# A change to a kernel

A Trainium2 kernel in raw Bass. Each change is traced through the code before it is run; then its result is given, and at the end why.

## The inputs

From the reference program:

~~~python
kernel_name = 'mk_early_fusion_d1_tok_img256_r4_36b31c'
~~~

The reference program's inputs, by name, type and shape:

~~~text
x: float32 [64, 64, 64, 64]
txt: float32 [64, 128, 64]
L0_tok_ln_q_w: float32 [64]
L0_tok_ln_q_b: float32 [64]
L0_tok_Wq: float32 [64, 64]
L0_tok_ln_kv_w: float32 [64]
L0_tok_ln_kv_b: float32 [64]
L0_tok_Wkv: float32 [128, 64]
L0_tok_proj_w: float32 [64, 64]
L0_tok_proj_b: float32 [64]
L0_attn_gamma: float32 [64]
L0_attn_beta: float32 [64]
L0_attn_Wq: float32 [64, 256]
L0_attn_Wk: float32 [64, 256]
L0_attn_Wv: float32 [64, 256]
L0_attn_Wg: float32 [64, 256]
L0_attn_bg: float32 [256]
L0_attn_Wo: float32 [256, 64]
L0_attn_bo: float32 [64]
L0_ffn_route_id: int32 [64]
L0_ffn_Wi: float32 [128, 64]
L0_ffn_bi: float32 [128]
L0_ffn_Wr: float32 [2, 16, 128, 128]
L0_ffn_br: float32 [2, 16, 128]
L0_ffn_Ws: float32 [2, 1, 128, 128]
L0_ffn_bs: float32 [2, 1, 128]
L0_ffn_Wo: float32 [64, 128]
L0_ffn_bo: float32 [64]
~~~

## The kernel

This version passes the check below. Parts that the changes do not touch are left out, as marked.

~~~python
from contextlib import ExitStack
import numpy as np
import concourse.bass as bass
from concourse import mybir
ALU = mybir.AluOpType
ACT = mybir.ActivationFunctionType
AX = mybir.AxisListType.X
F32 = mybir.dt.float32
F16 = mybir.dt.float16
I32 = mybir.dt.int32
P = 128
EPS = 1e-5
def wait(eng, semaphore, value):
    if isinstance(value, int) and value <= 0:
        return
    eng.wait_ge(semaphore, value)
def spread(ap, axis, count):
    ap = ap.unsqueeze(axis)
    shape = list(ap.shape)
    shape[axis] = count
    return ap.to_broadcast(shape)
# ... lines 22 to 26 left out
class Memory:
    def __init__(self, nc, stack, prefix=""):
        self.nc, self.stack, self.prefix = nc, stack, prefix
    def sb(self, name, shape, dtype=F32):
        return self.stack.enter_context(self.nc.sbuf_tensor(self.prefix + name, shape, dtype))
    def ps(self, name, shape, dtype=F32):
        return self.stack.enter_context(self.nc.psum_tensor(self.prefix + name, shape, dtype))
    def sem(self, name):
        return self.stack.enter_context(self.nc.semaphore(self.prefix + name))
def setup_weights(nc, m, w, k):
    with ExitStack() as stack:
        t = Memory(nc, stack)
        C = 64
        wkv = t.sb("wkv", [P, C])
        wv = t.sb("wv", [C, C])
# ... lines 42 to 62 left out
        bank = [t.ps(f"sbank{i}", [P, 512]) for i in range(2)]
        loaded, zeroed, made = t.sem("loaded"), t.sem("zeroed"), t.sem("made")
        vec, product, moved = t.sem("vec"), t.sem("product"), t.sem("moved")
        n_loads = [0]
        with nc.Block() as block:
            @block.sync
            def _(sp):
# ... lines 70 to 95 left out
                    load(bss[16 * n:16 * n + 16, :], w["ffn_bs"][n, 0].partition_broadcast(16))
                load(wo_nat[:], w["ffn_Wo"])
                load(k.bi[:], w["ffn_bi"].unsqueeze(1))
                load(k.route[:], w["ffn_route_id"].unsqueeze(0))
# ... lines 100 to 106 stand in the diff
                pool.wait_ge(zeroed, len(clear))
                pool.affine_select(out=k.ident[:], in_=k.ident[:], compare_op=ALU.not_equal, fill=1.0,
                                   base=0, pattern=[[-1, P]], channel_multiplier=1).then_inc(made, 1)
                pool.wait_ge(made, 1)
                pool.tensor_copy(k.ident16[:], k.ident[:]).then_inc(made, 1)
            steps = [0]
            @block.vector
            def _(dve):
                def step(instruction):
                    steps[0] += 1
                    instruction.then_inc(vec, 1)
                    dve.wait_ge(vec, steps[0])
# ... lines 119 to 125 stand in the diff
                step(dve.tensor_scalar(wkv_sum[:], wkv_sum[:], -1.0 / C, None, ALU.mult))
                for d in range(2):
                    step(dve.tensor_scalar(wkv2[:, d, :], wkv[:], wkv_sum[:, 0:1], None, ALU.add))
                step(dve.tensor_tensor(wvb[:], wv[:], kvb_row[:], ALU.mult))
                step(dve.tensor_reduce(vbias[:], wvb[:], AX, ALU.add))
                step(dve.tensor_scalar(vbias_cols[:], ones[:], vbias[:, 0:1], None, ALU.mult))
                step(dve.tensor_scalar(qkvg_s[:], qkvg[:].rearrange("p a b -> p (a b)"), 64.0, None, ALU.mult))
# ... lines 133 to 145 left out
                def copy(n, dst, src, scale=1.0):
                    dve.wait_ge(product, n + 1)
                    dve.tensor_scalar(dst, src, scale, None, ALU.mult).then_inc(moved, 1)
                def halves(n, dst, src_of, scale=1.0):
                    dve.wait_ge(product, n + 1)
                    dve.tensor_scalar(dst[0:64, 0:64], src_of(0), scale, None, ALU.mult)
                    dve.tensor_scalar(dst[64:128, 64:128], src_of(1), scale, None, ALU.mult).then_inc(moved, 1)
# ... lines 153 to 167 left out
                dve.tensor_scalar(wi_s[:], bank[1][:, 0:128], 64.0, None, ALU.mult).then_inc(moved, 1)
# ... lines 169 to 176 left out
            def _(pe):
# ... lines 178 to 185 left out
                pe.transpose(start()[:, 0:128], wkv2[:].rearrange("p a b -> p (a b)"), k.ident[:]).then_inc(product, 1)
                for src in (wq2, proj2, proj2):
                    pe.transpose(start()[:, 0:64], src[:].rearrange("p a b -> p (a b)"),
                                 k.ident[0:64, 0:64]).then_inc(product, 1)
# ... lines 190 to 192 left out
                pe.transpose(start()[:, 0:128], wi[:].rearrange("p a b -> p (a b)"), k.ident[:]).then_inc(product, 1)
                pe.transpose(start()[:, 0:64], wo_nat[:], k.ident[0:64, 0:64]).then_inc(product, 1)
                pe.transpose(start()[:, 0:32], brs[:], k.ident[0:32, 0:32]).then_inc(product, 1)
                for e in range(32):
                    pe.transpose(start()[:, 0:128], wr[:, e, :], k.ident[:]).then_inc(product, 1)
def local_attention(nc, x, k):
    PAIRS, RING = 32, 4
    NEWTON = 3
    ROOTING = 3 * NEWTON + 2
    with ExitStack() as stack:
        t = Memory(nc, stack)
# ... lines 204 to 215 stand in the diff
        logit = [t.sb(f"logit{i}", [P, 256]) for i in range(2)]
        expo = [t.sb(f"expo{i}", [P, 256]) for i in range(2)]
        top = t.sb("top", [P, 16])
        weight = t.sb("weight", [P, 256])
        denom = t.sb("denom", [P, 16])
        inv = [t.sb(f"inv{i}", [P, 16]) for i in range(2)]
        wv = [t.sb(f"wv{i}", [P, 16, P]) for i in range(2)]
        agg = [t.sb(f"agg{i}", [P, P]) for i in range(2)]
        agg_n, aggT = t.sb("agg_n", [P, P]), t.sb("aggT", [P, P])
        k_bank = [t.ps(f"k_bank{i}", [P, 4, P]) for i in range(2)]
        v_bank = [t.ps(f"v_bank{i}", [P, 4, P]) for i in range(2)]
# ... lines 227 to 235 stand in the diff
        top_ready, shifted, exp_ready = t.sem("top_ready"), t.sem("shifted"), t.sem("exp_ready")
        weight_ready, denom_ready, inv_ready = t.sem("weight_ready"), t.sem("denom_ready"), t.sem("inv_ready")
        v_mm, wv_done, agg_part, agg_ready = t.sem("v_mm"), t.sem("wv_done"), t.sem("agg_part"), t.sem("agg_ready")
        agg_n_ready, agg_turned, aggT_ready = t.sem("agg_n_ready"), t.sem("agg_turned"), t.sem("aggT_ready")
        proj_mm, h_ready = t.sem("proj_mm"), t.sem("h_ready")
        def over_pairs(eng, first, body, tail):
# ... lines 242 to 244 left out
            with eng.Fori(1, PAIRS // RING - 1) as g:
# ... lines 246 to 250 left out
        def known(r, least, most):
            return not isinstance(r, int) or least <= r <= most
        with nc.Block() as block:
            @block.sync
            def _(sp):
                def load(r, slot):
                    if known(r, RING, PAIRS):
                        sp.wait_ge(feat_turned, r - 1)
# ... lines 259 to 269 left out
            def _(pool):
                def features(r, slot, half):
                    u = 2 * r + half
                    loaded(pool, r, slot)
                    xp = x_pair[slot][:, :, 512 * half:512 * half + 512]
                    wait(pool, feat_done, u)
                    pool.tensor_tensor(f1[:], xp[:, 0, :], xp[:, 1, :], ALU.add).then_inc(feat_part, 1)
                    for i in (2, 3):
                        pool.wait_ge(feat_part, 4 * u + i - 1)
                        pool.tensor_tensor(f1[:], f1[:], xp[:, i, :], ALU.add).then_inc(feat_part, 1)
                    pool.wait_ge(feat_part, 4 * u + 3)
                    f = f1[:].rearrange("p (t j) -> p t j", j=4)
                    pool.tensor_tensor(f2[:], f[:, :, 0:2], f[:, :, 2:4], ALU.add).then_inc(feat_part, 1)
                    pool.wait_ge(feat_part, 4 * u + 4)
                    wait(pool, feat_turned, r - 1)
                    pool.tensor_tensor(feat_ch[slot % 2][:, half, :], f2[:, :, 0], f2[:, :, 1], ALU.add).then_inc(feat_done, 1)
                def sum_pixels(u, par):
                    wait(pool, wv_done, 4 * u + 4)
                    w = wv[par]
                    for n, half in enumerate((8, 4, 2)):
                        pool.tensor_tensor(w[:, 0:half], w[:, 0:half], w[:, half:2 * half], ALU.add).then_inc(agg_part, 1)
                        pool.wait_ge(agg_part, 3 * u + n + 1)
                    wait(pool, agg_n_ready, u - 1)
                    pool.tensor_tensor(agg[par][:], w[:, 0], w[:, 1], ALU.add).then_inc(agg_ready, 1)
                def first():
                    for r in range(2):
                        for half in range(2):
# ... lines 297 to 322 stand in the diff
                    act.wait_ge(shifted, u + 1)
                    act.activation(expo[par][:], logit[par][:], ACT.Exp).then_inc(exp_ready, 1)
# ... lines 325 to 346 stand in the diff
            @block.tensor
            def _(pe):
                def turn_pixels(r, slot, half, i):
# ... lines 350 to 365 stand in the diff
                    for half in range(2):
                        last = pe.transpose(q_bank[:, 256 + P * half:256 + P * half + P],
                                            q_hat[:, P * half:P * half + P], k.ident[:])
                    last.then_inc(q_turned, 1)
                def queries(r, slot):
                    pe.wait_ge(q_hatT_ready, r + 1)
                    for half in range(2):
                        last = pe.matmul(q_bank[:, P * half:P * half + P], q_hatT[:, P * half:P * half + P],
                                         k.w_q[:], start=True, stop=True)
                    last.then_inc(q_mm, 1)
                def project_pixels(u, slot, half, i, banks, weights, done, used):
                    wait(pe, used, 4 * u + i - 1)
                    pixels = x_pair[slot][:, i, 512 * half:512 * half + 512].rearrange("p (t j) -> p j t", j=4)
                    for j in range(4):
                        last = pe.matmul(banks[i % 2][:, j, :], pixels[:, j, :], weights[:], start=True, stop=True)
                    last.then_inc(done, 1)
                def keys(u, slot, half, i):
                    project_pixels(u, slot, half, i, k_bank, k.w_k, k_mm, kq_done)
                def values(u, slot, half, i):
                    project_pixels(u, slot, half, i, v_bank, k.w_v, v_mm, wv_done)
                def turn(u):
                    pe.wait_ge(agg_n_ready, u + 1)
                    wait(pe, h_ready, u)
                    pe.transpose(a_bank[:, 0:P], agg_n[:], k.ident[:]).then_inc(agg_turned, 1)
                def project(u):
                    pe.wait_ge(aggT_ready, u + 1)
                    pe.matmul(a_bank[:, P:2 * P], aggT[:], k.w_proj[:], start=True, stop=True).then_inc(proj_mm, 1)
                def first():
                    for half in range(2):
# ... lines 395 to 425 stand in the diff
                    for u in (2 * PAIRS - 2, 2 * PAIRS - 1):
                        turn(u)
                        project(u)
# ... lines 429 to 458 stand in the diff
                                           ALU.mult, ALU.add))
                    out = rstd[slot % 2][:].rearrange("p g m -> p (g m)")
                    for turn in range(NEWTON):
                        step(dve.scalar_tensor_tensor(out=half_sq[:], in0=root[:], scalar=-0.5, in1=root[:],
                                                      op0=ALU.mult, op1=ALU.mult))
                        step(dve.tensor_tensor(half_sq[:], half_sq[:], var[:], ALU.mult))
                        if turn == NEWTON - 1:
                            wait(dve, wv_done, 8 * (r - 1))
                            dve.scalar_tensor_tensor(out=out, in0=half_sq[:], scalar=1.5, in1=root[:],
                                                     op0=ALU.add, op1=ALU.mult).then_inc(rstd_ready, 1)
                        else:
# ... lines 470 to 501 stand in the diff
                    dve.tensor_tensor(logit[par][:].rearrange("p (a h) -> p a h", h=8),
                                      logit[par][:].rearrange("p (a h) -> p a h", h=8),
                                      spread(rs, 2, 8), ALU.mult).then_inc(logits_ready, 1)
                    dve.wait_ge(logits_ready, u + 1)
                    dve.tensor_reduce(top[:], logit[par][:].rearrange("p (n g) -> p g n", g=16), AX, ALU.max).then_inc(top_ready, 1)
                    dve.wait_ge(top_ready, u + 1)
# ... lines 508 to 531 stand in the diff
                    wait(dve, agg_turned, u)
                    dve.tensor_tensor(agg_n[:].rearrange("p (g d) -> p g d", d=8),
                                      agg[half][:].rearrange("p (g d) -> p g d", d=8),
                                      spread(inv[half][:], 2, 8), ALU.mult).then_inc(agg_n_ready, 1)
                def finish(u, r, slot, half):
                    dve.wait_ge(proj_mm, u + 1)
                    dve.wait_ge(feat_c_ready, r + 1)
                    dve.tensor_tensor(k.h_tok[:, bass.ds(2 * r, 2), half, :],
                                      a_bank[:, P:2 * P].rearrange("p (m c) -> p m c", m=2),
# ... lines 541 to 572 stand in the diff
                over_pairs(dve, first, body, tail)
def centred_and_scaled(t, name, groups):
    return dict(sum=t.sb(name + "_sum", [P, groups]), cent=t.sb(name + "_cent", [P, groups, 64]),
                sq=t.sb(name + "_sq", [P, groups, 64]), var=t.sb(name + "_var", [P, groups]),
                split=[t.sb(f"{name}_split{i}", [P, groups, 2, 64], F16) for i in range(2)])
def normalise_and_turn(nc, source_of, target_of, chunks, groups, var_scale, var_add, k, affine):
    banks = groups // 8
    with ExitStack() as stack:
        t = Memory(nc, stack, "attn_" if affine else "ffn_")
        b = centred_and_scaled(t, "norm", groups)
        bank = [t.ps(f"turn{i}", [P, 8, P], F16) for i in range(2 * banks)]
        summed, centred, squared, varied = t.sem("summed"), t.sem("centred"), t.sem("squared"), t.sem("varied")
        var_added, rooted, scaled = t.sem("var_added"), t.sem("rooted"), t.sem("scaled")
        split_hi, split_ready, turned, moved = t.sem("split_hi"), t.sem("split_ready"), t.sem("turned"), t.sem("moved")
# ... lines 587 to 593 left out
        with nc.Block() as block:
            @block.vector
            def _(dve):
                def body(n, par):
                    h = source_of(n)
                    dve.tensor_reduce(b["sum"][:], h, AX, ALU.add).then_inc(summed, 1)
                    dve.wait_ge(summed, n + 1)
                    wait(dve, squared, n)
                    dve.scalar_tensor_tensor(out=b["cent"][:], in0=spread(b["sum"][:], 2, 64), scalar=-1.0 / 64,
                                             in1=h, op0=ALU.mult, op1=ALU.add).then_inc(centred, 1)
                    dve.wait_ge(squared, n + 1)
                    wait(dve, rooted, n)
                    dve.tensor_reduce(b["var"][:], b["sq"][:], AX, ALU.add).then_inc(varied, 1)
                    dve.wait_ge(varied, n + 1)
                    dve.tensor_scalar(b["var"][:], b["var"][:], var_scale, var_add, ALU.mult, ALU.add).then_inc(var_added, 1)
                    dve.wait_ge(rooted, n + 1)
                    dve.tensor_tensor(b["cent"][:], b["cent"][:], spread(b["var"][:], 2, 64), ALU.mult).then_inc(scaled, 1)
                    dve.wait_ge(scaled, passes * n + 1)
                    if affine:
                        dve.tensor_tensor(b["cent"][:], b["cent"][:], spread(k.gamma_row[:], 1, groups), ALU.mult).then_inc(scaled, 1)
                        dve.wait_ge(scaled, passes * n + 2)
                        dve.tensor_tensor(b["cent"][:], b["cent"][:], spread(k.beta_row[:], 1, groups), ALU.add).then_inc(scaled, 1)
# ... lines 616 to 626 left out
                    pool.tensor_tensor(b["var"][:], b["var"][:], minus_half(k, [P, groups]), ALU.pow).then_inc(rooted, 1)
# ... lines 628 to 654 left out
def tied_scores(nc, zT, h_half, h_source, k):
    with ExitStack() as stack:
        t = Memory(nc, stack)
        qk = [t.sb(f"qk{i}", [P, 2, 2, 64, 32]) for i in range(2)]
        score, top, denom, inv = t.sb("score", [P, 4, 64]), t.sb("stop", [P, 4]), t.sb("sdenom", [P, 4]), t.sb("sinv", [P, 4])
        att2 = t.sb("att2", [P, 4, 64, 2])
        bank = [t.ps(f"qk_bank{i}", [P, 4, 2, 2, 32]) for i in range(4)]
# ... lines 662 to 674 left out
        with nc.Block() as block:
# ... lines 676 to 680 left out
            def _(pe):
                def project(u, g, j):
                    for s in range(64):
                        a = s // 4
                        if s % 4 == 0:
                            n = 16 * u + a - 4
                            wait(pe, moved_a if a % 2 == 0 else moved_v, n // 2 + 1 if n >= 0 else 0)
                        for part in range(2):
                            last = pe.matmul(bank[a % 4][:, s % 4].rearrange("p k h c -> p (k h c)"),
                                             zT[:, s, P * j:P * j + P], k.w_qk[:, part, P * g:P * g + P],
                                             start=(part == 0), stop=(part == 1))
                        if s % 4 == 3:
                            last.then_inc(projected, 1)
# ... lines 694 to 718 left out
            def _(dve):
# ... lines 720 to 723 left out
                scale = 32 ** -0.5 * 384 ** -0.5
# ... lines 725 to 746 left out
def tied_output(nc, zT, h_half, k):
    CH, CHUNKS = 8, 24
    with ExitStack() as stack:
# ... lines 750 to 759 left out
        mixed, gated_ready, turned, moved = t.sem("mixed"), t.sem("gated_ready"), t.sem("turned"), t.sem("moved")
# ... lines 761 to 772 left out
        with nc.Block() as block:
            @block.tensor
            def _(pe):
                def project(n, par):
                    for i in range(CH):
                        wait(pe, v_ready, CH * n + i - 1)
                        wait(pe, gate_raw, CH * n + i - 1)
                        for part in range(2):
                            last = pe.matmul(vg_bank[i % 2][:], zcols[:, n * CH + i, :], k.w_vg[:, part],
                                             start=(part == 0), stop=(part == 1))
                        last.then_inc(vg_mm, 1)
# ... lines 784 to 792 left out
                def turn(n, par):
                    pe.wait_ge(gated_ready, 4 * n + 4)
                    for a in range(4):
                        wait(pe, moved, 4 * n + a - 1)
                        for i in range(2):
                            for half in range(2):
                                last = pe.transpose(t_bank[a % 2][:, 2 * i + half],
                                                    gated[par][:, 2 * a + i, P * half:P * half + P], k.ident[:])
                        last.then_inc(turned, 1)
                        if a:
                            output(n, a - 1)
                    output(n, 3)
# ... lines 805 to 820 left out
            def _(act):
                def values(n, par):
                    wait(act, mixed, 4 * (n - 2) + 4)
                    for i in range(CH):
                        act.wait_ge(vg_mm, CH * n + i + 1)
                        act.activation(v[par][:, i], vg_bank[i % 2][:, 0:256], ACT.Copy, scale=1.0 / 64).then_inc(v_ready, 1)
# ... lines 827 to 841 left out
            def _(dve):
# ... lines 843 to 849 left out
                def multiply(n, par):
                    dve.wait_ge(gate_ready, n + 1)
                    wait(dve, turned, 4 * (n - 2) + 4)
                    for a in range(4):
                        dve.wait_ge(mixed, 4 * n + a + 1)
                        view = "p i (h c) -> p h i c"
                        dve.tensor_tensor(gated[par][:, :, 64 * a:64 * a + 64].rearrange(view, h=2), o_bank[a % 2][:],
                                          gate[par][:, :, 64 * a:64 * a + 64].rearrange(view, h=2), ALU.mult).then_inc(gated_ready, 1)
                def add(n):
# ... lines 859 to 868 left out
def feed_forward(nc, zT, h_dram, out, k):
    B, L, RING = 64, 384, 4
    with ExitStack() as stack:
# ... lines 872 to 876 left out
        bank = [[t.ps(f"ff_bank{n}_{i}", [P, 512]) for i in range(2)] for n in range(4)]
# ... lines 878 to 895 left out
        with nc.Block() as block:
# ... lines 897 to 948 left out
            def _(act):
                def relu_of(n, b, slot):
# ... lines 951 to 953 left out
                    bias = k.bi[:, 0:1] if n == 0 else w_sel[slot][:, n - 1, P:P + 1]
                    act.activation(hid[n][par][:], bank[n][par][:, 0:L], ACT.Relu, bias=bias,
                                   scale=1.0 / 64 if n == 0 else 1.0).then_inc(relu[n], 1)
# ... lines 957 to 962 left out
            def _(dve):
                def hidden(b, slot):
# ... lines 965 to 967 left out
                    dve.tensor_scalar(hid[1][par][:], bank[1][par][:, 0:L], w_sel[slot][:, 0, P:P + 1], 0.0,
                                      ALU.add, ALU.max).then_inc(relu[1], 1)
                def finish(b, slot):
                    dve.wait_ge(res_ready[slot], count(16, b, slot))
                    dve.tensor_tensor(res[slot][:], res[slot][:], spread(k.ffn_bo_row[:], 1, 3), ALU.add).then_inc(res_biased, 1)
                    dve.wait_ge(res_biased, b + 1)
                    dve.wait_ge(mm[3], b + 1)
                    if inside(b - RING):
                        dve.wait_ge(stored[slot], count(16, b, slot) - 16)
                    dve.tensor_tensor(final[slot][:], bank[3][slot % 2][:, 0:192].rearrange("p (j c) -> p j c", j=3),
                                      res[slot][:], ALU.add).then_inc(final_ready, 1)
                def body(b, slot):
                    for n, step in ((3, finish), (1, hidden)):
                        if inside(b - n):
                            step(b - n, (slot - n) % RING)
                over_rows(dve, body, 3)
class Kept:
    def __init__(self, m):
# ... lines 986 to 992 stand in the diff
        self.gamma_row, self.beta_row = sb("gamma_row", [P, 64]), sb("beta_row", [P, 64])
        self.attn_bo_row, self.ffn_bo_row = sb("attn_bo_row", [P, 64]), sb("ffn_bo_row", [P, 64])
        self.bg_row, self.attn_wo = sb("bg_row", [P, 256]), sb("attn_wo", [P, 2, 64])
        self.w_qk, self.w_vg = sb("w_qk", [P, 2, 512], F16), sb("w_vg", [P, 2, 512], F16)
# ... lines 997 to 999 left out
def early_fusion(nc, x, w, out):
    B, L, C = 64, 384, 64
    h_dram = nc.dram_tensor("h_scratch", (B, L, C), F32, kind="Internal").ap()
    h2_dram = nc.dram_tensor("h2_scratch", (B, L, C), F32, kind="Internal").ap()
# ... lines 1004 to 1039 left out
def kernel(**inputs):
# ... lines 1041 to 1043 left out
    arrays, weights = {}, {}
# ... lines 1045 to 1053 left out
~~~

## The check

Each version is built for the chip and then run in the instruction-level simulator with its race detector on. The run must end, and the outputs must be finite and agree with the reference within bounds. A version can fail by a data race, a semaphore race, a deadlock, NaN or inf, wrong values, a read of memory that it has not written, or a refusal by the build. The simulator fills memory that was never written with NaN and refuses most reads of bytes that still belong to an earlier tile.

## Change 1, to the kernel above

~~~diff
--- before.py
+++ after.py
@@ -100,7 +100,7 @@
                 load(k.h_tok[:, :, 2, :], w["txt"].rearrange("b t c -> t b c"))
             @block.gpsimd
             def _(pool):
-                clear = [(k.ident, 0.0), (k.parity, 0.0), (k.stat_sel, 0.0), (k.w_k, 0.0), (k.w_v, 0.0),
+                clear = [(k.ident, 0.0), (k.parity, 0.0), (k.centre, 0.0), (k.w_k, 0.0), (k.w_v, 0.0),
                          (k.w_q, 0.0), (k.w_proj, 0.0), (ones, 1.0), (k.half, -0.5)]
                 for tile, value in clear:
                     pool.memset(tile[:], value).then_inc(zeroed, 1)
@@ -119,7 +119,8 @@
                 dve.wait_ge(loaded, n_loads[0])
                 dve.wait_ge(made, 2)
                 for img in range(2):
-                    step(dve.memset(k.stat_sel[64 * img:64 * img + 64, 30 + img:31 + img], 1.0 / C))
+                    step(dve.memset(k.centre[64 * img:64 * img + 64, 64 * img:64 * img + 64], -1.0 / C))
+                step(dve.tensor_tensor(k.centre[:], k.centre[:], k.ident[:], ALU.add))
                 step(dve.tensor_reduce(k.parity[:], k.ident[:].rearrange("p (t a) -> p a t", a=2), AX, ALU.add))
                 step(dve.tensor_tensor(wkv[:], wkv[:], kvw_row[:], ALU.mult))
                 step(dve.tensor_reduce(wkv_sum[:], wkv[:], AX, ALU.add))
@@ -204,12 +205,12 @@
         x_pair = [t.sb(f"x_pair{i}", [P, 4, 1024]) for i in range(RING)]
         f1, f2 = t.sb("f1", [P, 512]), t.sb("f2", [P, P, 2])
         feat_ch = [t.sb(f"feat_ch{i}", [P, 2, P]) for i in range(2)]
-        stats, var = t.sb("stats", [P, 34, 2, 3]), t.sb("var", [P, 68])
+        squares, var = t.sb("squares", [P, 34, 2]), t.sb("var", [P, 68])
+        mean_sq = t.sb("mean_sq", [P, 4, 64])
         root, half_sq = t.sb("root", [P, 68]), t.sb("half_sq", [P, 68])
         rstd = [t.sb(f"rstd{i}", [P, 34, 2]) for i in range(2)]
         feat = [t.sb(f"feat{i}", [P, 256]) for i in range(2)]
         feat_c = [t.sb(f"feat_c{i}", [P, 256]) for i in range(2)]
-        q_cent = t.sb("q_cent", [P, 256])
         q_hat, q_hatT = t.sb("q_hat", [P, 256]), t.sb("q_hatT", [P, 256])
         q = [t.sb(f"q{i}", [P, 2, P]) for i in range(2)]
         kq = t.sb("kq", [P, 16, P])
@@ -227,9 +228,9 @@
         x_bank = [t.ps(f"x_bank{i}", [P, 4, 2, 64]) for i in range(2)]
         q_bank, a_bank = t.ps("q_bank", [P, 512]), t.ps("a_bank", [P, 512])
         x_loaded = [t.sem(f"x_loaded{i}") for i in range(RING)]
-        feat_part, feat_done, x_turned, stats_done = t.sem("feat_part"), t.sem("feat_done"), t.sem("x_turned"), t.sem("stats_done")
-        feat_turned, feat_ready, feat_stats = t.sem("feat_turned"), t.sem("feat_ready"), t.sem("feat_stats")
-        q_centred, rooting, rstd_ready = t.sem("q_centred"), t.sem("rooting"), t.sem("rstd_ready")
+        feat_part, feat_done, x_turned, squared = t.sem("feat_part"), t.sem("feat_done"), t.sem("x_turned"), t.sem("squared")
+        feat_turned, feat_ready, feat_squared = t.sem("feat_turned"), t.sem("feat_ready"), t.sem("feat_squared")
+        rooting, rstd_ready = t.sem("rooting"), t.sem("rstd_ready")
         q_hat_ready, q_turned, q_hatT_ready = t.sem("q_hat_ready"), t.sem("q_turned"), t.sem("q_hatT_ready")
         q_mm, q_ready, feat_c_ready = t.sem("q_mm"), t.sem("q_ready"), t.sem("feat_c_ready")
         k_mm, kq_done, logits_raw, logits_ready = t.sem("k_mm"), t.sem("kq_done"), t.sem("logits_raw"), t.sem("logits_ready")
@@ -297,26 +298,41 @@
                             features(r, r, half)
                 def body(r, slot):
                     more = known(r, 0, PAIRS - 3)
+                    if more:
+                        features(r + 2, (slot + 2) % RING, 0)
                     if known(r, 1, PAIRS):
                         sum_pixels(2 * r - 1, 1)
                     if more:
-                        features(r + 2, (slot + 2) % RING, 0)
+                        features(r + 2, (slot + 2) % RING, 1)
                     sum_pixels(2 * r, 0)
-                    if more:
-                        features(r + 2, (slot + 2) % RING, 1)
                 over_pairs(pool, first, body, lambda: sum_pixels(2 * PAIRS - 1, 1))
             @block.scalar
             def _(act):
                 def copy(dst, src, after, count, done, scale=1.0):
                     act.wait_ge(after, count)
                     act.activation(dst, src, ACT.Copy, scale=scale).then_inc(done, 1)
-                def prepare_a(r, slot):
+                def square_pixels(r, half, i):
+                    step = 8 * r + 4 * half + i
+                    act.wait_ge(x_turned, step + 1)
+                    if half == 0 and i == 0:
+                        wait(act, rooting, ROOTING * (r - 1) + 1)
+                    for j in range(4):
+                        for img in range(2):
+                            group = 16 * half + 4 * i + j
+                            act.activation(x_bank[i % 2][:, j, img], x_bank[i % 2][:, j, img], ACT.Square,
+                                           accum_out=squares[:, group, img:img + 1]).then_inc(squared, 1)
+                def patch_means(r, slot):
                     wait(act, feat_c_ready, r - 1)
                     copy(feat[slot % 2][:], q_bank[:, 0:256], feat_turned, r + 1, feat_ready, 1.0 / 16)
-                def prepare_b(r, slot):
+                    wait(act, feat_squared, 4 * r)
+                    for n in range(4):
+                        act.activation(mean_sq[:, n], a_bank[:, 256 + 64 * n:320 + 64 * n], ACT.Square, scale=1.0 / 16,
+                                       accum_out=squares[:, 32 + n // 2, n % 2:n % 2 + 1]).then_inc(feat_squared, 1)
+                def affine_means(r):
                     act.wait_ge(q_turned, r + 1)
                     act.activation(q_hatT[:], q_bank[:, 256:512], ACT.Identity, bias=k.lnq_b[:, 0:1],
                                    scale=k.lnq_w[:, 0:1]).then_inc(q_hatT_ready, 1)
+                def move_queries(r, slot):
                     wait(act, kq_done, 8 * (r - 2) + 8)
                     copy(q[slot % 2][:].rearrange("p a b -> p (a b)"), q_bank[:, 0:256], q_mm, r + 1, q_ready)
                 def exponential(u, par):
@@ -325,22 +341,31 @@
                 def turned(u):
                     copy(aggT[:], a_bank[:, 0:128], agg_turned, u + 1, aggT_ready)
                 def first():
-                    prepare_a(0, 0)
-                    prepare_b(0, 0)
+                    for half in range(2):
+                        for i in range(4):
+                            square_pixels(0, half, i)
+                    patch_means(0, 0)
                 def body(r, slot):
                     more = known(r, 0, PAIRS - 2)
-                    nxt = (slot + 1) % RING
-                    exponential(2 * r, 0)
-                    if known(r, 1, PAIRS):
-                        turned(2 * r - 2)
-                    if more:
-                        prepare_a(r + 1, nxt)
-                    exponential(2 * r + 1, 1)
-                    if known(r, 1, PAIRS):
-                        turned(2 * r - 1)
-                    if more:
-                        prepare_b(r + 1, nxt)
+                    before = known(r, 1, PAIRS)
+                    for half in range(2):
+                        u = 2 * r + half
+                        for i in range(4):
+                            if i == 2:
+                                if half == 0:
+                                    affine_means(r)
+                                if half or before:
+                                    exponential(u - 1, 1 - half)
+                                if half == 0:
+                                    move_queries(r, slot)
+                            if more:
+                                square_pixels(r + 1, half, i)
+                        if before:
+                            turned(u - 2)
+                        if more and half == 0:
+                            patch_means(r + 1, (slot + 1) % RING)
                 def tail():
+                    exponential(2 * PAIRS - 1, 1)
                     turned(2 * PAIRS - 2)
                     turned(2 * PAIRS - 1)
                 over_pairs(act, first, body, tail)
@@ -350,16 +375,21 @@
                     step = 8 * r + 4 * half + i
                     if half == 0 and i == 0:
                         loaded(pe, r, slot)
-                    wait(pe, stats_done, 4 * step - 4)
+                    wait(pe, squared, 8 * step - 8)
                     pixels = x_pair[slot][:, i, 512 * half:512 * half + 512].rearrange("p (t j) -> p j t", j=4)
                     for j in range(4):
-                        last = pe.transpose(x_bank[i % 2][:, j].rearrange("p m c -> p (m c)"), pixels[:, j, :], k.ident[:])
+                        last = pe.matmul(x_bank[i % 2][:, j].rearrange("p m c -> p (m c)"), pixels[:, j, :], k.centre[:],
+                                         start=True, stop=True)
                     last.then_inc(x_turned, 1)
                 def prepare_a(r, slot):
                     pe.wait_ge(feat_done, 2 * r + 2)
                     wait(pe, q_ready, r)
                     for half in range(2):
-                        last = pe.transpose(q_bank[:, P * half:P * half + P], feat_ch[slot % 2][:, half, :], k.ident[:])
+                        pe.transpose(q_bank[:, P * half:P * half + P], feat_ch[slot % 2][:, half, :], k.ident[:])
+                    wait(pe, q_hat_ready, r)
+                    for half in range(2):
+                        last = pe.matmul(a_bank[:, 256 + P * half:256 + P * half + P], feat_ch[slot % 2][:, half, :],
+                                         k.centre[:], start=True, stop=True)
                     last.then_inc(feat_turned, 1)
                 def prepare_b(r, slot):
                     pe.wait_ge(q_hat_ready, r + 1)
@@ -395,31 +425,28 @@
                         for i in range(4):
                             turn_pixels(0, 0, half, i)
                     prepare_a(0, 0)
-                    prepare_b(0, 0)
-                    queries(0, 0)
                 def body(r, slot):
                     more, nxt, prev = known(r, 0, PAIRS - 2), (slot + 1) % RING, (slot - 1) % RING
                     before = known(r, 1, PAIRS)
                     for half in range(2):
+                        u = 2 * r + half
+                        place = (u - 1, slot, 0) if half else (u - 1, prev, 1)
                         for i in range(4):
-                            keys(2 * r + half, slot, half, i)
+                            if half == 0 and i == 2:
+                                prepare_b(r, slot)
                             if more:
                                 turn_pixels(r + 1, nxt, half, i)
-                        place = (2 * r, slot, 0) if half else (2 * r - 1, prev, 1)
-                        if half or before:
-                            values(*place, 0)
-                            values(*place, 1)
+                            if half == 0 and i == 2:
+                                queries(r, slot)
+                            keys(u, slot, half, i)
+                            if half or before:
+                                values(*place, i)
                         if before:
-                            turn(2 * r - 2 + half)
-                        if more and half:
-                            prepare_b(r + 1, nxt)
-                        if half or before:
-                            values(*place, 2)
-                            values(*place, 3)
+                            turn(u - 2)
+                        if more and half == 0:
+                            prepare_a(r + 1, nxt)
                         if before:
-                            project(2 * r - 2 + half)
-                        if more:
-                            (queries if half else prepare_a)(r + 1, nxt)
+                            project(u - 2)
                 def tail():
                     for i in range(4):
                         values(2 * PAIRS - 1, RING - 1, 1, i)
@@ -429,30 +456,15 @@
                 over_pairs(pe, first, body, tail)
             @block.vector
             def _(dve):
-                def pixel_stats(r, half, i):
-                    step = 8 * r + 4 * half + i
-                    dve.wait_ge(x_turned, step + 1)
-                    if half == 0 and i == 0:
-                        wait(dve, rooting, ROOTING * (r - 1) + 1)
-                    for j in range(4):
-                        group = 16 * half + 4 * i + j
-                        dve.bn_stats(stats[:, group].rearrange("p m s -> p (m s)"),
-                                     x_bank[i % 2][:, j].rearrange("p m c -> p c m")).then_inc(stats_done, 1)
                 def normalise_means(r, slot):
-                    dve.wait_ge(feat_ready, r + 1)
-                    f = feat[slot % 2]
-                    for half in range(2):
-                        last = dve.bn_stats(stats[:, 32 + half].rearrange("p m s -> p (m s)"),
-                                            f[:, P * half:P * half + P].rearrange("p (m c) -> p c m", m=2))
-                        last.then_inc(feat_stats, 1)
-                    dve.wait_ge(feat_stats, 2 * r + 2)
-                    dve.wait_ge(stats_done, 32 * r + 32)
+                    dve.wait_ge(feat_squared, 4 * r + 4)
+                    dve.wait_ge(squared, 64 * r + 64)
                     n = [ROOTING * r]
                     def step(instruction):
                         instruction.then_inc(rooting, 1)
                         n[0] = n[0] + 1
                         dve.wait_ge(rooting, n[0])
-                    step(dve.tensor_scalar(var[:], stats[:, :, :, 2].rearrange("p g m -> p (g m)"), 1.0 / 64, EPS,
+                    step(dve.tensor_scalar(var[:], squares[:].rearrange("p g m -> p (g m)"), 1.0 / 64, EPS,
                                            ALU.mult, ALU.add))
                     step(dve.tensor_scalar(root[:].bitcast(I32), var[:].bitcast(I32), 1, None, ALU.logical_shift_right))
                     step(dve.tensor_scalar(root[:].bitcast(I32), root[:].bitcast(I32), -1.0, float(0x5F3759DF),
@@ -470,32 +482,27 @@
                             step(dve.scalar_tensor_tensor(out=root[:], in0=half_sq[:], scalar=1.5, in1=root[:],
                                                           op0=ALU.add, op1=ALU.mult))
                     view = "p (g c) -> p g c"
-                    dve.tensor_tensor(q_cent[:].rearrange(view, g=4), f[:].rearrange(view, g=4),
-                                      spread(stats[:, 32:34, :, 1].rearrange("p g m -> p (g m)"), 2, 64),
-                                      ALU.subtract).then_inc(q_centred, 1)
-                    dve.wait_ge(q_centred, r + 1)
                     dve.wait_ge(rstd_ready, r + 1)
                     wait(dve, q_turned, r)
-                    dve.tensor_tensor(q_hat[:].rearrange(view, g=4), q_cent[:].rearrange(view, g=4),
-                                      spread(rstd[slot % 2][:, 32:34].rearrange("p g m -> p (g m)"), 2, 64),
-                                      ALU.mult).then_inc(q_hat_ready, 1)
+                    dve.scalar_tensor_tensor(out=q_hat[:].rearrange(view, g=4), in0=a_bank[:, 256:512].rearrange(view, g=4),
+                                             scalar=1.0 / 16, in1=spread(rstd[slot % 2][:, 32:34].rearrange("p g m -> p (g m)"), 2, 64),
+                                             op0=ALU.mult, op1=ALU.mult).then_inc(q_hat_ready, 1)
                 def residual(r, slot):
                     wait(dve, h_ready, 2 * (r - 2) + 2)
+                    dve.wait_ge(feat_ready, r + 1)
                     dve.tensor_tensor(feat_c[slot % 2][:].rearrange("p (f m) -> p f m", f=2),
                                       feat[slot % 2][:].rearrange("p (f m) -> p f m", f=2),
                                       spread(k.tok_const[:], 1, 2), ALU.add).then_inc(feat_c_ready, 1)
-                def logits(u, r, slot, half, more):
-                    par = half
-                    dve.wait_ge(q_ready, r + 1)
-                    for i in range(4):
-                        dve.wait_ge(k_mm, 4 * u + i + 1)
-                        dve.tensor_tensor(kq[:, 4 * i:4 * i + 4, :], k_bank[i % 2][:],
-                                          spread(q[slot % 2][:, half, :], 1, 4), ALU.mult).then_inc(kq_done, 1)
-                        if more:
-                            pixel_stats(r + 1, half, i)
+                def score(u, r, slot, half, i):
+                    dve.wait_ge(k_mm, 4 * u + i + 1)
+                    dve.tensor_tensor(kq[:, 4 * i:4 * i + 4, :], k_bank[i % 2][:],
+                                      spread(q[slot % 2][:, half, :], 1, 4), ALU.mult).then_inc(kq_done, 1)
+                def sum_scores(u, half):
                     dve.wait_ge(kq_done, 4 * u + 4)
                     wait(dve, exp_ready, u - 1)
-                    dve.tensor_reduce(logit[par][:], kq[:].rearrange("p n (h d) -> p (n h) d", d=8), AX, ALU.add).then_inc(logits_raw, 1)
+                    dve.tensor_reduce(logit[half][:], kq[:].rearrange("p n (h d) -> p (n h) d", d=8), AX, ALU.add).then_inc(logits_raw, 1)
+                def shift(u, r, slot, par):
+                    half = par
                     dve.wait_ge(logits_raw, u + 1)
                     dve.wait_ge(rstd_ready, r + 1)
                     rs = rstd[slot % 2][:, 16 * half:16 * half + 16].rearrange("p g m -> p (g m)")
@@ -508,24 +515,23 @@
                     dve.tensor_tensor(logit[par][:].rearrange("p (n g) -> p n g", g=16),
                                       logit[par][:].rearrange("p (n g) -> p n g", g=16),
                                       spread(top[:], 1, 16), ALU.subtract).then_inc(shifted, 1)
-                def weigh_values(u, slot, half):
-                    par = half
+                def weights(u, slot, half):
                     dve.wait_ge(exp_ready, u + 1)
                     wait(dve, wv_done, 4 * u)
                     rs = rstd[slot % 2][:, 16 * half:16 * half + 16].rearrange("p g m -> p (g m)")
                     dve.tensor_tensor(weight[:].rearrange("p (a h) -> p a h", h=8),
-                                      expo[par][:].rearrange("p (a h) -> p a h", h=8),
+                                      expo[half][:].rearrange("p (a h) -> p a h", h=8),
                                       spread(rs, 2, 8), ALU.mult).then_inc(weight_ready, 1)
-                    dve.tensor_reduce(denom[:], expo[par][:].rearrange("p (n g) -> p g n", g=16), AX, ALU.add).then_inc(denom_ready, 1)
+                    dve.tensor_reduce(denom[:], expo[half][:].rearrange("p (n g) -> p g n", g=16), AX, ALU.add).then_inc(denom_ready, 1)
                     dve.wait_ge(denom_ready, u + 1)
-                    dve.reciprocal(inv[par][:], denom[:]).then_inc(inv_ready, 1)
+                    dve.reciprocal(inv[half][:], denom[:]).then_inc(inv_ready, 1)
                     dve.wait_ge(weight_ready, u + 1)
                     wait(dve, agg_ready, u - 1)
-                    for i in range(4):
-                        dve.wait_ge(v_mm, 4 * u + i + 1)
-                        dve.tensor_tensor(wv[par][:, 4 * i:4 * i + 4, :].rearrange("p n (h d) -> p (n h) d", d=8),
-                                          v_bank[i % 2][:].rearrange("p n (h d) -> p (n h) d", d=8),
-                                          spread(weight[:, 64 * i:64 * i + 64], 2, 8), ALU.mult).then_inc(wv_done, 1)
+                def weigh(u, half, i):
+                    dve.wait_ge(v_mm, 4 * u + i + 1)
+                    dve.tensor_tensor(wv[half][:, 4 * i:4 * i + 4, :].rearrange("p n (h d) -> p (n h) d", d=8),
+                                      v_bank[i % 2][:].rearrange("p n (h d) -> p (n h) d", d=8),
+                                      spread(weight[:, 64 * i:64 * i + 64], 2, 8), ALU.mult).then_inc(wv_done, 1)
                 def normalise(u, half):
                     dve.wait_ge(agg_ready, u + 1)
                     dve.wait_ge(inv_ready, u + 1)
@@ -541,32 +547,35 @@
                                       feat_c[slot % 2][:, P * half:P * half + P].rearrange("p (m c) -> p m c", m=2),
                                       ALU.add).then_inc(h_ready, 1)
                 def first():
-                    for half in range(2):
-                        for i in range(4):
-                            pixel_stats(0, half, i)
                     normalise_means(0, 0)
                     residual(0, 0)
                 def body(r, slot):
                     more, nxt, prev = known(r, 0, PAIRS - 2), (slot + 1) % RING, (slot - 1) % RING
                     before = known(r, 1, PAIRS)
-                    logits(2 * r, r, slot, 0, more)
-                    if before:
-                        normalise(2 * r - 2, 0)
-                        weigh_values(2 * r - 1, prev, 1)
-                        finish(2 * r - 2, r - 1, prev, 0)
-                    logits(2 * r + 1, r, slot, 1, more)
-                    if before:
-                        normalise(2 * r - 1, 1)
-                    if more:
-                        normalise_means(r + 1, nxt)
-                    weigh_values(2 * r, slot, 0)
-                    if before:
-                        finish(2 * r - 1, r - 1, prev, 1)
-                    if more:
-                        residual(r + 1, nxt)
+                    for half in range(2):
+                        u = 2 * r + half
+                        if half or before:
+                            weights(u - 1, slot if half else prev, 1 - half)
+                        dve.wait_ge(q_ready, r + 1)
+                        for i in range(4):
+                            score(u, r, slot, half, i)
+                            if half or before:
+                                weigh(u - 1, 1 - half, i)
+                            if before and i == 2:
+                                normalise(u - 2, half)
+                        sum_scores(u, half)
+                        if more and half:
+                            normalise_means(r + 1, nxt)
+                        shift(u, r, slot, half)
+                        if before:
+                            finish(u - 2, r - 1, prev, half)
+                        if more and half:
+                            residual(r + 1, nxt)
                 def tail():
                     last = PAIRS - 1
-                    weigh_values(2 * last + 1, RING - 1, 1)
+                    weights(2 * last + 1, RING - 1, 1)
+                    for i in range(4):
+                        weigh(2 * last + 1, 1, i)
                     for half in range(2):
                         normalise(2 * last + half, half)
                         finish(2 * last + half, last, RING - 1, half)
@@ -986,7 +995,7 @@
         sb = m.sb
         self.ident, self.ident16, self.parity = sb("ident", [P, P]), sb("ident16", [P, P], F16), sb("parity", [P, 2])
         self.half = sb("minus_half", [P, 1])
-        self.stat_sel = sb("stat_sel", [P, 62])
+        self.centre = sb("centre", [P, P])
         self.w_k, self.w_v, self.w_q, self.w_proj = (sb(n, [P, P]) for n in ("w_k", "w_v", "w_q", "w_proj"))
         self.lnq_w, self.lnq_b, self.bi = sb("lnq_w", [P, 1]), sb("lnq_b", [P, 1]), sb("bi", [P, 1])
         self.tok_const = sb("tok_const", [P, P])
~~~

### Trace

1. The diff, hunk by hunk.
- Setup clears and fills `k.centre` [128,128] in place of `k.stat_sel`: two 64x64 blocks of -1/64, then plus the identity.
- Buffers: `stats` and `q_cent` go; `squares` [P,34,2] and `mean_sq` [P,4,64] come.
- Semaphores: `squared` and `feat_squared` replace `stats_done` and `feat_stats`; `q_centred` goes.
- Pool reorders features and pixel sums.
- ACT squares `x_bank` in place with accumulators, and squares `a_bank[:, 256:512]`.
- PE multiplies by `k.centre` into `x_bank`, adds a product into `a_bank[:, 256:512]`, and moves `prepare_b`, `queries` and `prepare_a`.
- DVE drops `bn_stats`, reads `a_bank` for `q_hat`, and interleaves `score` with `weigh`.
- `Kept` declares `centre`.

2. Does `centre` exist before use, and is it right? Pool clears all of it, and DVE waits `made` 2, which follows `zeroed`. The memsets and the add each go through `step`, which waits. The result is I - 1/64 within each 64 block, symmetric. `pixels.T @ centre` therefore gives centred channels with pixels on partitions. No printed line still names `stat_sel`.

3. Arithmetic. The sum of 64 centred squares times 1/64 is the variance. The patch features are sums of 16 pixels: `scale=1.0 / 16` inside Square gives squared means, and `q_hat` uses a_bank * 1/16 * rstd. Column 256+64n goes to `squares[:, 32 + n // 2, n % 2]`, which is (half, image), the order of `rstd[:, 32:34]`. Values agree.

4. Operands. ACT reads and writes fp32 PSUM, with its accumulator in SBUF. The `q_hat` instruction has one PSUM tensor input and one SBUF input. `mean_sq` is written for the accumulator only. Space: `stats` 816 B and `q_cent` 1024 B go, `squares` 272 B, `mean_sq` 1024 B and a net 264 B for `centre` arrive. That is a shrinkage.

5. `x_bank` reuse. Step s of `turn_pixels` waits `squared` 8s-8, and each step gives eight increments. Step 8 waits 56, so steps 0 to 6 are done, including step 6 in bank 0. Step 10 waits 72, so step 8 is done. The bank is free each time.

6. `squares` reuse. ACT at r=1 waits `rooting` 1, the variance step of r=0. At r=4 it waits 34, which is 11*3+1. ROOTING is 3 plus 8 steps, 11. DVE reads after `squared` 64r+64 and `feat_squared` 4r+4; `patch_means` gives four increments. These agree.

7. Does trip r=0 run? PE first does steps 0 to 7 and `prepare_a(0)`; ACT squares 64 times and gives `feat_squared` 4; DVE gives `q_hat_ready` 1. In the body PE does step 8, keys 0, step 9, keys 1, then `prepare_b`. ACT squares steps 8 and 9, then waits `q_turned` 1. PE step 10 needs `squared` 72, already given, then queries wait `q_hatT_ready` 1. ACT moves q and gives `q_ready` 1. Keys i=2 wait `kq_done` 1, which DVE gives after `q_ready`. In half 1 ACT runs exponential(0) before steps 14 and 15, and DVE `weights(0)` waits exactly that. `normalise_means(1)` waits `squared` 128, which needs nothing later on DVE.

8. A middle trip, r=5, half 0, u=10. Keys i=0 wait `kq_done` 39; values(9,0) wait `wv_done` 35; both come from the previous half. DVE `weights(9)` waits `exp_ready` 10, and ACT needs `shifted` 10 from the previous half. `normalise(8)` waits `agg_ready` 9, the Pool sum at the end of r=4. `turn(8)` waits `agg_n_ready` 9 and `h_ready` 8. `prepare_a(6)` waits `feat_done` 14, `q_ready` 6 and `q_hat_ready` 6, all earlier. `project(8)` follows and frees `finish(8)`. No cycle appears. At the last trip exponential(63), weights(63) and the two final turns stand in the tails, so the counts end at 64.

9. Ring buffers. A load of r+4 waits `feat_turned` r+3, `prepare_a(r+2)` at body r+1, half 0, after all values(2r+1) on the PE. Matmuls complete in program order, so `x_pair` is free. Any further load waits are left out. `rstd` waits `wv_done` 8r before the write for r+1, after weights(2r-1). `expo`, `logit`, `wv` and `feat_c` each keep a distance of two with waits that match. `denom` is no longer followed by a direct `inv_ready` wait, but `weights` waits `wv_done` from a later DVE instruction, and DVE is FIFO. That covers it.

10. `a_bank` bytes. `prepare_a` waits `q_hat_ready` r before rewriting columns 256 to 511; `q_hat` follows `feat_squared`, so both readers are done. By bytes it is ordered.

11. `a_bank` as one bank. [P,512] fp32 is exactly 2 KiB. What separates ACT's `copy(aggT[:], a_bank[:, 0:128], ...)` from the new PE product? At r=1, half 0, PE runs `turn(0)`, incrementing `agg_turned`, which starts ACT's read. PE goes straight on to `prepare_a(2)`, whose waits are `feat_done` 6, `q_ready` 2 and `q_hat_ready` 2, none given by `turned(0)`. After two transposes into `q_bank` it writes `a_bank[:, 256:...]`. Nothing orders this write with ACT's read of the same bank and partitions. The Trainium skill's PSUM page says TensorE write against ScalarE read in one bank and quadrant collides even at disjoint columns.

12. Are there more? `project(0)` waits only `aggT_ready` 1, while ACT continues into `patch_means(2)`, reading `a_bank[:, 256:512]`: the same hazard. In half 1, `turn(1)` can start after `agg_n_ready` 2 and write the bank while DVE reads it for `q_hat`. Before the change `a_bank` alternated strictly: `turn` waited `h_ready`, `project` waited `aggT_ready`, `finish` waited `proj_mm`. The new third region broke that chain.

13. `q_bank`. `prepare_b` waits `q_hat_ready` r+1, after ACT's copy; `queries` waits `q_hatT_ready`; `prepare_a` waits `q_ready`. This bank remains ordered.

14. Weighing. Values, counts and progress hold; no byte-level overlap was found. The fault left is the unordered sharing of bank `a_bank` between PE writes and ACT or DVE reads, first met at r=1. It is a collision where the accesses are judged by bank; by bytes alone the version would pass. The forecast is a race on the PSUM bank, with real room for a pass.

Verdict before the run: it fails with a data race (chance of passing: 45 in 100).

### Result

The version failed with a data race.

~~~text
PsumBankConflict: PSUM bank conflict (core 0): Activation READ(a_bank) and the earlier PE WRITE(a_bank) both use PSUM bank 7, partitions 0-31, and nothing orders them: the earlier instruction is PE instruction #221 and engine Activation is only synchronized with PE instructions through #217.
Prior Instruction I-2788 :  PE Matmult out=[dt.float32@a_bank_set+384:[[512, 128], [1, 128]]] in=[dt.float32@centre_set:[[128, 128], [1, 128]], dt.float32@feat_ch0_set+128:[[256, 128], [1, 128]]] start_tensor_calc=True stop_tensor_calc=True tile_size=(128, 128) tile_position=(0, 0)  update:S[feat_turned]++1
Current Instruction I-1488 : ACT Activation wait:S[agg_turned]>=1 out=[dt.float32@aggT_set:[[128, 128], [1, 128]]] in=[dt.float32@a_bank_set:[[512, 128], [1, 128]], 0, 1, 0] func=ActivationFunctionType.Copy  update:S[aggT_ready]++1
~~~

## Trying a fix

Step 11 found it. PE #221 is the half-1 product (`a_bank`+384, `feat_ch0`, so `prepare_a(2)`); ACT's copy for `agg_turned` >= 1 is ordered only through #217. The same slip of step 12 goes too when the product moves to `q_bank[:, 256:512]`, whose existing chain covers it.

~~~diff
--- before.py
+++ after.py
@@ -327,5 +327,5 @@
                     wait(act, feat_squared, 4 * r)
                     for n in range(4):
-                        act.activation(mean_sq[:, n], a_bank[:, 256 + 64 * n:320 + 64 * n], ACT.Square, scale=1.0 / 16,
+                        act.activation(mean_sq[:, n], q_bank[:, 256 + 64 * n:320 + 64 * n], ACT.Square, scale=1.0 / 16,
                                        accum_out=squares[:, 32 + n // 2, n % 2:n % 2 + 1]).then_inc(feat_squared, 1)
                 def affine_means(r):
@@ -389,5 +389,5 @@
                     wait(pe, q_hat_ready, r)
                     for half in range(2):
-                        last = pe.matmul(a_bank[:, 256 + P * half:256 + P * half + P], feat_ch[slot % 2][:, half, :],
+                        last = pe.matmul(q_bank[:, 256 + P * half:256 + P * half + P], feat_ch[slot % 2][:, half, :],
                                          k.centre[:], start=True, stop=True)
                     last.then_inc(feat_turned, 1)
@@ -485,5 +485,5 @@
                     dve.wait_ge(rstd_ready, r + 1)
                     wait(dve, q_turned, r)
-                    dve.scalar_tensor_tensor(out=q_hat[:].rearrange(view, g=4), in0=a_bank[:, 256:512].rearrange(view, g=4),
+                    dve.scalar_tensor_tensor(out=q_hat[:].rearrange(view, g=4), in0=q_bank[:, 256:512].rearrange(view, g=4),
                                              scalar=1.0 / 16, in1=spread(rstd[slot % 2][:, 32:34].rearrange("p g m -> p (g m)"), 2, 64),
                                              op0=ALU.mult, op1=ALU.mult).then_inc(q_hat_ready, 1)
~~~

`prepare_a` waits `q_ready` r, after the last `q_bank` read; DVE reads after `feat_squared`, and `prepare_b` reuses the columns after `q_hat_ready` r+1. `a_bank` returns to turn, copy, project, finish, each waiting for the one before. No count, wait or allocation changes, and every product is a single matmul with `start=True`. The risk left is a fault elsewhere in the reordered loop that the first one hid. Chance of passing: 88 in 100.

The patched version passed the check.

The run confirms the forecast: with the product in `q_bank`, the patched version passes, and no second fault shows. The patch cures the fault and keeps all that the change set out to do. It was not run on a chip. No wait had to be added, since `prepare_b` already waited `q_hat_ready` r+1. The kept `q_hat_ready` wait in `prepare_a` is implied by `q_ready`. The three lines were tested only together.

## Why change 1 failed

The rule comes from the message and the Trainium skill's PSUM page: two engines on one bank and quadrant must be ordered, even at disjoint columns. Before the change the PE's next `a_bank` write after `turn` was `project`, which waits `aggT_ready`.

A chip would be exposed too: the skill measured `PSUM_COLLISION` for a TensorE write overlapping a ScalarE read at disjoint columns, mostly with wrong data read. Whether these two overlap in time on silicon is not run.

The trace in hindsight. The forecast before the run of the change was right, though it gave a pass 45 in 100. Step 11 decided it, with the same pair of accesses as the message.

Step 12's further pairs, `project(0)` against `patch_means(2)` and `turn(1)` against the DVE read for `q_hat`, follow from the code but were not reported. The patched version has neither, since both readers now use `q_bank`.

Step 14 left open whether accesses are judged by bytes or by bank; the message settles it as bank and partitions. The patched version's pass supports the arithmetic, space and progress of steps 3 to 9, whose lines it keeps apart from the bank used. Step 9's ring argument rests on the printed `feat_turned` wait; any further load waits are left out.

To carry over. When a change puts a new region into free columns of a PSUM bank that other engines already use, check that every new write and read is ordered with every access that another engine makes to that bank in the same 32-partition quadrants, not just with those of the same columns.
